# A change to a kernel

A Trainium2 kernel in Tile for eight cores. Each change is traced through the code before it is run; then its result is given, and at the end why.

## The inputs

From the reference program:

~~~python
kernel_name = 'mk_xattn_ffn_d2_seqx_r4_2d5f15'
~~~

The reference program's inputs, by name, type and shape, before any split over the cores:

~~~text
x: bfloat16 [8, 112, 1024]
ctx_4096: bfloat16 [8, 375, 1024]
mask_BxSxS2_ff0: bfloat16 [8, 112, 375]
L0_xattn_Wq: bfloat16 [1024, 1024]
L0_xattn_bq: bfloat16 [1024]
L0_xattn_Wk: bfloat16 [1024, 1024]
L0_xattn_bk: bfloat16 [1024]
L0_ffn_A: bfloat16 [4, 16, 1024]
L0_ffn_B: bfloat16 [4, 1024, 16]
L0_ffn_Wr: bfloat16 [4, 1024]
L1_xattn_wq: bfloat16 [1024, 4096]
L1_xattn_wk: bfloat16 [1024, 1024]
L1_xattn_wv: bfloat16 [1024, 1024]
L1_xattn_wo: bfloat16 [4096, 1024]
L1_ffn_route_w: bfloat16 [8, 1024]
L1_ffn_A: bfloat16 [8, 16, 1024]
L1_ffn_Bw: bfloat16 [8, 1024, 16]
~~~

## The kernel

This version passes the check below.

~~~python
import ml_dtypes
import numpy as np
import concourse.bass as bass
from concourse import mybir
from concourse.libnrt import PhysicalAddress, get_dma_mask_from_physical, logical_to_physical_core_id
F32 = mybir.dt.float32
BF16 = mybir.dt.bfloat16
ACT = mybir.ActivationFunctionType
ALU = mybir.AluOpType
AX = mybir.AxisListType
T = 112
S = 375
PC = 125
NC = 3
D = 1024
KD = 8
HQ = 32
HKV = 8
DK = 128
EPS = 1e-5
NEG = -3.0e38
def input_shard_spec():
    allc = ("core_a", "core_b", "hbm")
    return {
        "x": (allc, None, None),
        "ctx_4096": (allc, None, None),
        "mask_BxSxS2_ff0": (allc, None, None),
        "L0_xattn_Wq": (None, ("core_a", "core_b")),
        "L0_xattn_Wk": (None, "hbm"),
    }
def _rope_tables():
    inv = 1.0 / 10000.0 ** (np.arange(0, DK, 2, dtype=np.float32) / DK)
    ang = np.arange(S, dtype=np.float32)[None, :] * inv[:, None]
    cos = np.concatenate([np.cos(ang), np.cos(ang)], axis=0)
    sin = np.concatenate([-np.sin(ang), np.sin(ang)], axis=0)
    return cos.astype(ml_dtypes.bfloat16), sin.astype(ml_dtypes.bfloat16)
def kernel(tc, ins, outs):
    nc = tc.nc
    out = outs[0]
    cos_np, sin_np = _rope_tables()
    consts_d = nc.inline_tensor(np.concatenate([np.eye(128).astype(ml_dtypes.bfloat16), cos_np, sin_np], axis=1), name="consts_c")
    import contextlib
    with contextlib.ExitStack() as es:
        const = es.enter_context(tc.sbuf_pool(name="const", bufs=1))
        wpool = es.enter_context(tc.sbuf_pool(name="wpool", bufs=1))
        work = es.enter_context(tc.sbuf_pool(name="work", bufs=1))
        rot_ = es.enter_context(tc.sbuf_pool(name="rot", bufs=2))
        small = es.enter_context(tc.sbuf_pool(name="small", bufs=4))
        es.enter_context(tc.manual_schedule(engines={mybir.EngineType.PE, mybir.EngineType.SP}))
        psum = es.enter_context(tc.psum_pool(name="psum", bufs=1))
        def ps(tag, bufs, shape=None, dtype=F32):
            return psum.tile(shape or [128, 512], dtype, name=tag, tag=tag, bufs=bufs)
        nc.scalar.preload_act_table_set("natural_log_exp_and_others")
        consts = const.tile([128, 128 + 2 * S], BF16, name="consts")
        nc.scalar.dma_start(out=consts[:], in_=consts_d[:, :])
        ident, cos, sin = consts[:, 0:128], consts[:, 128:128 + S], consts[:, 128 + S:]
        ctx = const.tile([PC, NC, D], BF16, name="ctx")
        cin = ins["ctx_4096"][0].rearrange("(c p) d -> p c d", p=PC)
        for c in range(NC):
            nc.sync.dma_start(out=ctx[:, c, :], in_=cin[:, c, :])
        xs = const.tile([T, D], BF16, name="xs")
        wk_in = ins["L1_xattn_wk"][:, :].rearrange("(k p) n -> p k n", p=128)
        wv_in = ins["L1_xattn_wv"][:, :].rearrange("(k p) n -> p k n", p=128)
        wq_in = ins["L1_xattn_wq"][:, :].rearrange("(k p) n -> p k n", p=128)
        wo_in = ins["L1_xattn_wo"][:, :].rearrange("(h p) n -> p h n", p=128)
        wk0_in = ins["L0_xattn_Wk"][:, :].rearrange("(k p) n -> p k n", p=128)
        def wtile():
            return wpool.tile([128, KD, 512], BF16, name="w", tag="w", bufs=10)
        wk_t = [wtile(), wtile()]
        nc.sync.dma_start(out=wk_t[0][:, :, 0:256], in_=wk_in[:, :, 0:256])
        nc.sync.dma_start(out=xs[:], in_=ins["x"][0])
        wq0 = wpool.tile([128, KD, 256], BF16, name="wq0")
        nc.sync.dma_start(out=wq0[:], in_=ins["L0_xattn_Wq"][:, :].rearrange("(k p) n -> p k n", p=128))
        wk0 = wtile()
        for h in range(2):
            nc.sync.dma_start(out=wk0[:, :, h * 256:(h + 1) * 256], in_=wk0_in[:, :, h * 256:(h + 1) * 256])
        bqr = const.tile([KD, 128], BF16, name="bqr")
        nc.sync.dma_start(out=bqr[:], in_=ins["L0_xattn_bq"][:].rearrange("(k p) -> k p", p=128))
        nc.sync.dma_start(out=wk_t[0][:, :, 256:512], in_=wk_in[:, :, 256:512])
        nc.sync.dma_start(out=wk_t[1][:], in_=wk_in[:, :, 512:1024])
        ar0 = const.tile([68, D], BF16, name="ar0")
        nc.sync.dma_start(out=ar0[0:64, :], in_=ins["L0_ffn_A"][:, :, :].rearrange("e r f -> (e r) f"))
        nc.sync.dma_start(out=ar0[64:68, :], in_=ins["L0_ffn_Wr"][:, :])
        ones = const.tile([128, 128], BF16, name="ones")
        nc.vector.memset(ones[:], 1.0)
        inv_d = const.tile([128, 128], BF16, name="inv_d")
        nc.vector.memset(inv_d[:], 1.0 / D)
        def rsqrt(a):
            nc.scalar.activation(out=a, in_=a, func=ACT.Ln)
            nc.scalar.activation(out=a, in_=a, func=ACT.Exp, scale=-0.5)
        def ln_stats(src):
            st = small.tile([T, 2, nc.vector.BN_STATS_DIM], F32, name="st", tag="st")
            for h in range(2):
                nc.vector.bn_stats(out=st[:, h, :], in_=src[:, h * 512:(h + 1) * 512])
            mv = small.tile([T, 2], F32, name="mv", tag="mv")
            nc.vector.bn_aggr(out=mv[:], in_=st[:])
            rs = small.tile([T, 1], F32, name="rs", tag="rs")
            nc.vector.tensor_scalar(out=rs[:], in0=mv[:, 1:2], scalar1=EPS, scalar2=None, op0=ALU.add)
            rsqrt(rs[:])
            ln = rot_.tile([T, D], BF16, name="ln", tag="ln")
            for h in range(2):
                nc.vector.tensor_scalar(out=ln[:, h * 512:(h + 1) * 512], in0=src[:, h * 512:(h + 1) * 512],
                                        scalar1=mv[:, 0:1], scalar2=rs[:, 0:1], op0=ALU.subtract, op1=ALU.mult)
            return ln
        def ln_T(ln, tag):
            lt = work.tile([128, KD, T], BF16, name=tag)
            tp = ps("tp", 2, [128, KD, 128], BF16)
            for h in range(2):
                for k in range(h * 4, h * 4 + 4):
                    nc.tensor.transpose(tp[:, k, 0:T], ln[:, k * 128:(k + 1) * 128], ident[0:T, 0:T])
            nc.vector.tensor_copy(out=lt[:, 0:4, :], in_=tp[:, 0:4, 0:T])
            nc.scalar.copy(out=lt[:, 4:8, :], in_=tp[:, 4:8, 0:T])
            return lt
        def rope(dst, src, width, tab, cs, sn, eng):
            rt = rot_.tile([128, 512], BF16, name="rt", tag="rt")
            nc.scalar.copy(out=rt[0:64, 0:width], in_=src[64:128, 0:width])
            nc.scalar.copy(out=rt[64:128, 0:width], in_=src[0:64, 0:width])
            nc.vector.tensor_tensor(out=dst, in0=tab(src[:, 0:width], None), in1=tab(None, cs), op=ALU.mult)
            t2 = rot_.tile([128, 512], BF16, name="t2", tag="t2")
            eng.tensor_tensor(out=tab(t2[:, 0:width], None), in0=tab(rt[:, 0:width], None), in1=tab(None, sn), op=ALU.mult)
            nc.vector.tensor_tensor(out=dst, in0=dst, in1=tab(t2[:, 0:width], None), op=ALU.add)
        def warm(n):
            p = ps("s", 2)
            for _ in range(n):
                nc.tensor.matmul(p[:, 0:128], ones[:], ones[:], start=True, stop=True)
        warm(28)
        ct = const.tile([128, KD, S], BF16, name="ct")
        for c in range(NC):
            tp = ps("tp", 2, [128, KD, 128], BF16)
            for k in range(KD):
                nc.tensor.transpose(tp[:, k, 0:PC], ctx[:, c, k * 128:(k + 1) * 128], ident[0:PC, 0:PC])
            nc.scalar.copy(out=ct[:, 0:4, c * PC:(c + 1) * PC], in_=tp[:, 0:4, 0:PC])
            nc.vector.tensor_copy(out=ct[:, 4:8, c * PC:(c + 1) * PC], in_=tp[:, 4:8, 0:PC])
        ln = ln_stats(xs)
        warm(16)
        kT = [const.tile([128, S], BF16, name=f"kT{g}") for g in range(HKV)]
        def k_proj(g):
            p = ps("proj", 2)
            for k in range(KD):
                nc.tensor.matmul(p[:, 0:S], wk_t[g // 4][:, k, (g % 4) * 128:(g % 4 + 1) * 128], ct[:, k, :], start=k == 0, stop=k == KD - 1)
            rope(kT[g][:], p, S, lambda a, t: a if t is None else t, cos, sin, nc.vector)
        k_proj(0)
        k_proj(1)
        lt0 = ln_T(ln, "lt0")
        NM = 2 * 512 + 4
        msl = work.tile([128, NM], BF16, name="msl")
        tp = ps("tp", 2, [128, KD, 128], BF16)
        nc.tensor.transpose(tp[:, 0, 0:KD], bqr[:], ident[0:KD, 0:KD])
        bq = const.tile([128, KD], BF16, name="bq")
        nc.vector.tensor_copy(out=bq[:], in_=tp[:, 0, 0:KD])
        pm = [ps("proj", 2), ps("proj", 2)]
        def m_block(h, kk):
            for k in range(KD):
                nc.tensor.matmul(pm[kk][:, h * 256:(h + 1) * 256], wq0[:, k, kk * 128:(kk + 1) * 128],
                                 wk0[:, k, h * 256:(h + 1) * 256], start=k == 0, stop=k == KD - 1)
        m_block(0, 0)
        m_block(0, 1)
        m_block(1, 0)
        nc.scalar.copy(out=msl[:, 0:512], in_=pm[0][:])
        pb = ps("s", 2)
        for j in range(4):
            for k in range(KD):
                nc.tensor.matmul(pb[:, j:j + 1], wk0[:, k, j * 128:(j + 1) * 128], bq[:, k:k + 1], start=k == 0, stop=k == KD - 1)
        nc.vector.tensor_copy(out=msl[:, 1024:1028], in_=pb[:, 0:4])
        m_block(1, 1)
        nc.scalar.copy(out=msl[:, 512:768], in_=pm[1][:, 0:256])
        nc.vector.tensor_copy(out=msl[:, 768:1024], in_=pm[1][:, 256:512])
        mall = work.tile([128, 8, NM], BF16, name="mall", tag="big")
        with tc.collective(replica_groups=[list(range(8))], shared_outs=[mall[:]], sems=1) as cc:
            (recv,) = cc.sems
            inc = cc.remote_dma_broadcast_einops(mall[:], msl[:], remote_sem=recv, repeat="R p f -> S p R f")
            cc.wait_inc(recv, inc, acquire=[mall[:]])
        every = [work.tile([T, 7, 512], BF16, name=f"every{h}") for h in range(2)]
        mine = [work.tile([T, 512], BF16, name=f"mine{h}") for h in range(2)]
        wv_t = [wtile(), wtile()]
        nc.vector.tensor_copy(out=wv_t[0][0:1, 0, 0:1], in_=msl[0:1, 1023:1024])
        nc.sync.dma_start(out=wv_t[0][:, :, 0:256], in_=wv_in[:, :, 0:256])
        nc.sync.dma_start(out=wv_t[0][:, :, 256:512], in_=wv_in[:, :, 256:512])
        b0 = const.tile([128, 4, 8, 16], BF16, name="b0")
        nc.sync.dma_start(out=b0[:], in_=ins["L0_ffn_B"][:, :, :].rearrange("e (p j) r -> p e j r", p=128))
        nc.sync.dma_start(out=wv_t[1][:], in_=wv_in[:, :, 512:1024])
        mask = const.tile([T, S], BF16, name="mask")
        nc.sync.dma_start(out=mask[:], in_=ins["mask_BxSxS2_ff0"][0])
        a1 = const.tile([128, D], BF16, name="a1")
        rw1 = const.tile([8, D], BF16, name="rw1")
        b1 = const.tile([128, 8, 8, 16], BF16, name="b1")
        wq_t, wo_t = [], []
        def load_wq(g):
            t = wtile()
            nc.sync.dma_start(out=t[:], in_=wq_in[:, :, g * 512:(g + 1) * 512])
            wq_t.append(t)
        def load_wo(g):
            t = wtile()[:].rearrange("p (h a) n -> p h (a n)", a=2)
            nc.sync.dma_start(out=t, in_=wo_in[:, g * 4:(g + 1) * 4, :])
            wo_t.append(t)
        load_wq(0); load_wq(1)
        nc.sync.dma_start(out=a1[:], in_=ins["L1_ffn_A"][:, :, :].rearrange("e r f -> (e r) f"))
        nc.sync.dma_start(out=rw1[:], in_=ins["L1_ffn_route_w"][:, :])
        load_wq(2)
        nc.sync.dma_start(out=b1[:], in_=ins["L1_ffn_Bw"][:, :, :].rearrange("e (p j) r -> p e j r", p=128))
        for g in range(3, HKV):
            load_wo(g - 3); load_wq(g)
        for g in range(HKV - 3, HKV):
            load_wo(g)
        for g in range(2, HKV):
            k_proj(g)
        at0 = const.tile([128, KD, 69], BF16, name="at0")
        tp = ps("tp", 2, [128, KD, 128], BF16)
        for k in range(KD):
            nc.tensor.transpose(tp[:, k, 0:68], ar0[:, k * 128:(k + 1) * 128], ident[0:68, 0:68])
        nc.scalar.copy(out=at0[:, :, 0:68], in_=tp[:, :, 0:68])
        nc.vector.memset(at0[:, :, 68:69], 1.0 / D)
        b0p = const.tile([128, 8, 64], BF16, name="b0p")
        nc.gpsimd.tensor_copy(out=b0p[:].rearrange("p j (e r) -> p e j r", e=4), in_=b0[:])
        bt0 = const.tile([64, 128, KD], BF16, name="bt0")
        bt0f = bt0[:].rearrange("e p j -> e (p j)")
        b1p = const.tile([128, 8, 128], BF16, name="b1p")
        nc.gpsimd.tensor_copy(out=b1p[:].rearrange("p j (e r) -> p e j r", e=8), in_=b1[:])
        bt1 = const.tile([128, 128, KD], BF16, name="bt1")
        bt1f = bt1[:].rearrange("e p j -> e (p j)")
        def bt0_T():
            tp = ps("tp", 2, [128, KD, 128], BF16)
            for j in range(8):
                nc.tensor.transpose(tp[0:64, j, :], b0p[:, j, :], ident)
            nc.scalar.mul(out=bt0[:].rearrange("e p j -> e j p"), in_=tp[0:64, :, :], mul=4.0)
        vv = const.tile([PC, NC, D], BF16, name="vv")
        fill = []
        def v_half(h, c, part, box):
            def go():
                if part == 0:
                    box.append(ps("proj", 2))
                p = box[0]
                for k in range(part * 4, part * 4 + 4):
                    nc.tensor.matmul(p[0:PC, :], ct[:, k, c * PC:(c + 1) * PC], wv_t[h][:, k, :], start=k == 0, stop=k == KD - 1)
                if part == 1:
                    nc.scalar.copy(out=vv[:, c, h * 512:(h + 1) * 512], in_=p[0:PC, :])
            return go
        for h in range(2):
            for c in range(NC):
                box = []
                fill += [v_half(h, c, 0, box), v_half(h, c, 1, box)]
        def filler(n):
            for _ in range(n):
                if fill:
                    fill.pop(0)()
        qb = work.tile([128, KD], F32, name="qb")
        for h in range(2):
            nc.vector.tensor_copy(out=qb[:, h * 4:(h + 1) * 4], in_=mall[:, h, 1024:1028])
        q0T = work.tile([128, KD, T], BF16, name="q0T")
        for j in range(KD):
            p = ps("s", 2)
            for k in range(KD):
                col = (k % 2) * 512 + (j % 4) * 128
                nc.tensor.matmul(p[:, 0:T], mall[:, (k // 2) * 2 + j // 4, col:col + 128], lt0[:, k, :],
                                 start=k == 0, stop=k == KD - 1)
            if j % 2:
                nc.vector.tensor_scalar(out=q0T[:, j, :], in0=p[:, 0:T], scalar1=qb[:, j:j + 1], scalar2=None, op0=ALU.add)
            else:
                nc.scalar.activation(out=q0T[:, j, :], in_=p[:, 0:T], func=ACT.Identity, bias=qb[:, j:j + 1])
        accs = [ps("acc", 2, [128, 4, T]), ps("acc", 2, [128, 4, T])]
        for k in range(KD):
            nc.tensor.matmul(accs[k // 4][:, k % 4, :], xs[:, k * 128:(k + 1) * 128], ident[0:T, 0:T], start=k % 4 == 0, stop=False)
        p = ps("s", 2)
        for j in range(KD):
            nc.tensor.matmul(p[0:T, 0:S], q0T[:, j, :], ct[:, j, :], start=j == 0, stop=j == KD - 1)
        nm = small.tile([T, 1], F32, name="nm", tag="nm")
        nc.vector.tensor_reduce(out=nm[:], in_=p[0:T, 0:S], axis=AX.X, op=ALU.max, negate=True)
        sc0 = 1.0 / 32.0
        nc.vector.tensor_scalar(out=nm[:], in0=nm[:], scalar1=sc0, scalar2=None, op0=ALU.mult)
        pr = rot_.tile([T, S], BF16, name="pr", tag="pr", bufs=8)
        sm = small.tile([T, 1], F32, name="sm", tag="sm", bufs=8)
        nc.scalar.activation(out=pr[:], in_=p[0:T, 0:S], func=ACT.Exp, bias=nm[:, 0:1], scale=sc0, accum_out=sm[:])
        rc = small.tile([T, 1], F32, name="rc", tag="rc", bufs=8)
        nc.vector.reciprocal(out=rc[:], in_=sm[:])
        nc.vector.tensor_scalar(out=pr[:], in0=pr[:], scalar1=rc[:, 0:1], scalar2=None, op0=ALU.mult)
        filler(2)
        tp = ps("tp", 2, [128, KD, 128], BF16)
        for c in range(NC):
            nc.tensor.transpose(tp[0:PC, c, 0:T], pr[:, c * PC:(c + 1) * PC], ident[0:T, 0:T])
        prT = work.tile([PC, NC, T], BF16, name="prT")
        nc.vector.tensor_copy(out=prT[:], in_=tp[0:PC, 0:NC, 0:T])
        bt0_T()
        for k in range(KD):
            for c in range(NC):
                nc.tensor.matmul(accs[k // 4][:, k % 4, :], ctx[:, c, k * 128:(k + 1) * 128], prT[:, c, :], start=False, stop=c == NC - 1 and k % 4 == 3)
        def evac_sq(tag):
            xT = work.tile([128, KD, T], BF16, name="xT" + tag, tag="xT")
            sq = work.tile([128, KD, T], BF16, name="sq" + tag, tag="sq")
            for b in range(2):
                nc.vector.tensor_copy(out=xT[:, b * 4:(b + 1) * 4, :], in_=accs[b][:])
                nc.scalar.activation(out=sq[:, b * 4:(b + 1) * 4, :], in_=accs[b][:], func=ACT.Square)
            return xT, sq
        csn0 = const.tile([T, 68], F32, name="csn0")
        xT, sq = evac_sq("a")
        filler(1)
        p = ps("s", 2)
        for k in range(KD):
            nc.tensor.matmul(p[0:T, 0:68], ones[:, 0:T], at0[:, k, 0:68], start=k == 0, stop=k == KD - 1)
        nc.scalar.mul(out=csn0[:], in_=p[0:T, 0:68], mul=-1.0)
        p = ps("s", 2)
        p2 = ps("s", 2)
        for b in range(2):
            for k in range(b * 4, b * 4 + 4):
                nc.tensor.matmul(p[0:T, 0:69], xT[:, k, :], at0[:, k, :], start=k == 0, stop=k == KD - 1)
            for k in range(b * 4, b * 4 + 4):
                nc.tensor.matmul(p2[0:T, 0:1], sq[:, k, :], inv_d[:, 0:1], start=k == 0, stop=k == KD - 1)
        mn = work.tile([T, 1], F32, name="mn")
        nc.vector.tensor_copy(out=mn[:], in_=p[0:T, 68:69])
        rs = work.tile([T, 1], F32, name="rs0")
        nc.vector.scalar_tensor_tensor(out=rs[:], in0=mn[:], scalar=mn[:, 0:1], in1=p2[0:T, 0:1], op0=ALU.mult, op1=ALU.subtract)
        nc.vector.tensor_scalar(out=rs[:], in0=rs[:], scalar1=-1.0, scalar2=EPS, op0=ALU.mult, op1=ALU.add)
        rsqrt(rs[:])
        lg = work.tile([T, 8], F32, name="lg")
        nc.vector.memset(lg[:], NEG)
        nc.vector.scalar_tensor_tensor(out=lg[:, 0:4], in0=csn0[:, 64:68], scalar=mn[:, 0:1], in1=p[0:T, 64:68], op0=ALU.mult, op1=ALU.add)
        top = work.tile([T, 8], F32, name="top")
        nc.vector.max(out=top[:], in_=lg[:])
        mu0 = work.tile([T, 64], F32, name="mu0")
        nc.vector.scalar_tensor_tensor(out=mu0[:], in0=csn0[:, 0:64], scalar=mn[:, 0:1], in1=p[0:T, 0:64], op0=ALU.mult, op1=ALU.add)
        ntop = work.tile([T, 1], F32, name="ntop")
        nc.vector.tensor_scalar(out=ntop[:], in0=top[:, 0:1], scalar1=rs[:, 0:1], scalar2=-1.0, op0=ALU.mult, op1=ALU.mult)
        ge = work.tile([T, 4], F32, name="ge")
        nc.scalar.activation(out=ge[:], in_=lg[:, 0:4], func=ACT.Exp, bias=ntop[:, 0:1], scale=rs[:, 0:1])
        gs = work.tile([T, 1], F32, name="gs")
        gate = work.tile([T, 4], F32, name="gate")
        nc.vector.scalar_tensor_tensor(out=gate[:], in0=lg[:, 0:4], scalar=top[:, 1:2], in1=ge[:],
                                       op0=ALU.is_ge, op1=ALU.mult, accum_out=gs[:])
        nc.vector.reciprocal(out=gs[:], in_=gs[:])
        nc.vector.tensor_scalar(out=gate[:], in0=gate[:], scalar1=gs[:, 0:1], scalar2=rs[:, 0:1], op0=ALU.mult, op1=ALU.mult)
        gm = work.tile([T, 4, 16], BF16, name="gm")
        nc.vector.tensor_tensor(out=gm[:], in0=mu0[:].rearrange("t (e r) -> t e r", r=16),
                                in1=gate[:].unsqueeze(2).to_broadcast([T, 4, 16]), op=ALU.mult)
        filler(2)
        tp = ps("tp", 2, [128, KD, 128], BF16)
        nc.tensor.transpose(tp[0:64, 0, 0:T], gm[:].rearrange("t e r -> t (e r)"), ident[0:T, 0:T])
        gmT = work.tile([64, T], BF16, name="gmT")
        nc.vector.tensor_copy(out=gmT[:], in_=tp[0:64, 0, 0:T])
        for k in range(KD):
            nc.tensor.matmul(accs[k // 4][:, k % 4, :], bt0f[:, k * 128:(k + 1) * 128], gmT[:], start=False, stop=k % 4 == 3, skip_group_check=True)
        xT, sq = evac_sq("b")
        filler(1)
        p = ps("s", 2)
        for k in range(KD):
            nc.tensor.matmul(p[:, 0:T], inv_d[:], xT[:, k, :], start=k == 0, stop=k == KD - 1)
        mnb = work.tile([128, T], F32, name="mnb")
        nc.scalar.copy(out=mnb[:], in_=p[:, 0:T])
        p2 = ps("s", 2)
        for k in range(KD):
            nc.tensor.matmul(p2[:, 0:T], inv_d[:], sq[:, k, :], start=k == 0, stop=k == KD - 1)
        lt2 = work.tile([128, KD, T], BF16, name="lt2")
        for b in range(2):
            nc.vector.tensor_tensor(out=lt2[:, b * 4:(b + 1) * 4, :], in0=accs[b][:], in1=mnb[:].unsqueeze(1).to_broadcast([128, 4, T]), op=ALU.subtract)
        m2 = work.tile([128, T], F32, name="m2")
        nc.scalar.activation(out=m2[:], in_=mnb[:], func=ACT.Square)
        rsb = work.tile([128, T], F32, name="rsb")
        nc.vector.scalar_tensor_tensor(out=rsb[:], in0=p2[:, 0:T], scalar=EPS, in1=m2[:], op0=ALU.add, op1=ALU.subtract)
        rsqrt(rsb[:])
        cosq = work.tile([128, T], BF16, name="cosq")
        nc.vector.tensor_tensor(out=cosq[:], in0=cos[:, 0:T], in1=rsb[:], op=ALU.mult)
        sinq = work.tile([128, T], BF16, name="sinq")
        nc.vector.tensor_tensor(out=sinq[:], in0=sin[:, 0:T], in1=rsb[:], op=ALU.mult)
        filler(2)
        msk = const.tile([T, S], F32, name="msk")
        nc.gpsimd.tensor_scalar(out=msk[:], in0=mask[:], scalar1=float(np.sqrt(DK)), scalar2=None, op0=ALU.mult)
        isq = float(1.0 / np.sqrt(DK))
        def tab(a, t):
            if t is None:
                return a.rearrange("p (h t) -> p h t", h=4)
            return t[:, 0:T].unsqueeze(1).to_broadcast([128, 4, T])
        qT, oT = {}, {}
        def q_parts(g):
            box = []
            def part(i):
                def go():
                    if i == 0:
                        box.append(ps("proj", 2))
                    p = box[0]
                    for k in range(KD):
                        nc.tensor.matmul(p[:, i * T:(i + 1) * T], wq_t[g][:, k, i * 128:(i + 1) * 128], lt2[:, k, :],
                                         start=k == 0, stop=k == KD - 1)
                    if i == 3:
                        qT[g] = rot_.tile([128, 4, T], BF16, name="qT", tag="qT", bufs=3)
                        rope(qT[g][:], p, 4 * T, tab, cosq, sinq, nc.gpsimd)
                return go
            return [part(i) for i in range(4)]
        def wo_mm(g, i, k, last=False):
            nc.tensor.matmul(accs[k // 4][:, k % 4, :], wo_t[g][:, i, k * 128:(k + 1) * 128], oT[g][:, i * T:(i + 1) * T],
                             start=False, stop=last, skip_group_check=True)
        def wo_parts(g):
            return [lambda i=i: [wo_mm(g, i, k) for k in range(KD)] for i in range(4)]
        for f in q_parts(0) + q_parts(1):
            f()
        at1 = const.tile([128, KD, 137], BF16, name="at1")
        csn = const.tile([T, 136], F32, name="csn")
        def at1_T():
            tp = ps("tp", 2, [128, KD, 128], BF16)
            for k in range(KD):
                nc.tensor.transpose(tp[:, k, :], a1[:, k * 128:(k + 1) * 128], ident)
            nc.scalar.copy(out=at1[:, :, 0:128], in_=tp[:])
        def rw1_T():
            tp = ps("tp", 2, [128, KD, 128], BF16)
            for k in range(KD):
                nc.tensor.transpose(tp[:, k, 0:8], rw1[:, k * 128:(k + 1) * 128], ident[0:8, 0:8])
            nc.scalar.copy(out=at1[:, :, 128:136], in_=tp[:, :, 0:8])
            nc.vector.memset(at1[:, :, 136:137], 1.0 / D)
        def bt1_T():
            tp = ps("tp", 2, [128, KD, 128], BF16)
            for j in range(8):
                nc.tensor.transpose(tp[:, j, :], b1p[:, j, :], ident)
            nc.scalar.copy(out=bt1[:].rearrange("e p j -> e j p"), in_=tp[:])
        def colsum():
            p = ps("s", 2)
            for k in range(KD):
                nc.tensor.matmul(p[0:T, 0:136], ones[:, 0:T], at1[:, k, 0:136], start=k == 0, stop=k == KD - 1)
            nc.scalar.mul(out=csn[:], in_=p[0:T, 0:136], mul=-1.0)
        prs, pT, box_o = {}, {}, {}
        def s_head(g, i):
            s = ps("s", 2)
            nc.tensor.matmul(s[0:T, 0:S], qT[g][:, i, :], kT[g][:], start=True, stop=True)
            nmx = small.tile([T, 1], F32, name="nmx", tag="nmx", bufs=8)
            nc.vector.tensor_tensor_reduce(out=s[0:T, 0:S], in0=s[0:T, 0:S], in1=msk[:], scale=-isq, scalar=3.0e38,
                                           op0=ALU.add, op1=ALU.min, accum_out=nmx[:])
            pr = rot_.tile([T, S], BF16, name="pr", tag="pr", bufs=8)
            sm = small.tile([T, 1], F32, name="sm", tag="sm", bufs=8)
            nc.scalar.activation(out=pr[:], in_=s[0:T, 0:S], func=ACT.Exp, bias=nmx[:, 0:1], scale=-1.0, accum_out=sm[:])
            rc = small.tile([T, 1], F32, name="rc", tag="rc", bufs=8)
            nc.vector.reciprocal(out=rc[:], in_=sm[:])
            nc.vector.tensor_scalar(out=pr[:], in0=pr[:], scalar1=rc[:, 0:1], scalar2=None, op0=ALU.mult)
            prs[g, i] = pr
        def t_chunk(g, c):
            if c == 0:
                pT[g] = rot_.tile([PC, NC, 4 * T], BF16, name="pT", tag="pT")
            tp = ps("tp", 2, [128, 1024], BF16)
            for i in range(4):
                nc.tensor.transpose(tp[0:PC, i * T:(i + 1) * T], prs[g, i][:, c * PC:(c + 1) * PC], ident[0:T, 0:T])
            if c == 1:
                nc.vector.tensor_copy(out=pT[g][:, c, :], in_=tp[0:PC, 0:4 * T])
            else:
                nc.scalar.copy(out=pT[g][:, c, :], in_=tp[0:PC, 0:4 * T])
        def av(g):
            o = ps("proj", 2)
            for c in range(NC):
                nc.tensor.matmul(o[:, 0:4 * T], vv[:, c, g * 128:(g + 1) * 128], pT[g][:, c, :], start=c == 0, stop=c == NC - 1)
            oT[g] = rot_.tile([128, 4 * T], BF16, name="oT", tag="oT", bufs=3)
            nc.scalar.copy(out=oT[g][:], in_=o[:, 0:4 * T])
        extra = [at1_T, rw1_T, bt1_T, colsum]
        for g in range(HKV):
            qp = q_parts(g + 2) if g + 2 < HKV else []
            wp = wo_parts(g - 2) if g >= 2 else []
            for i in range(4):
                s_head(g, i)
                if g:
                    if i == 1:
                        t_chunk(g - 1, 0); t_chunk(g - 1, 1)
                    elif i == 2:
                        t_chunk(g - 1, 2)
                    elif i == 3:
                        av(g - 1)
                else:
                    filler(1)
                if qp:
                    qp[i]()
                if wp:
                    wp[i]()
                elif g == 1:
                    extra[i]()
        g = HKV - 1
        for f in wo_parts(g - 1):
            f()
        for c in range(NC):
            t_chunk(g, c)
        av(g)
        for b in range(2):
            for i in range(4):
                for k in range(b * 4, b * 4 + 4):
                    wo_mm(g, i, k, last=i == 3 and k % 4 == 3)
        x3T, sq = evac_sq("c")
        p = ps("s", 2)
        p2 = ps("s", 2)
        for b in range(2):
            for k in range(b * 4, b * 4 + 4):
                nc.tensor.matmul(p[0:T, 0:137], x3T[:, k, :], at1[:, k, :], start=k == 0, stop=k == KD - 1)
            for k in range(b * 4, b * 4 + 4):
                nc.tensor.matmul(p2[0:T, 0:1], sq[:, k, :], inv_d[:, 0:1], start=k == 0, stop=k == KD - 1)
        st2 = work.tile([T, 1], F32, name="st2")
        nc.vector.tensor_copy(out=st2[:], in_=p[0:T, 136:137])
        mu = work.tile([T, 136], F32, name="mu")
        nc.vector.scalar_tensor_tensor(out=mu[:], in0=csn[:], scalar=st2[:, 0:1], in1=p[0:T, 0:136], op0=ALU.mult, op1=ALU.add)
        top1 = work.tile([T, 1], F32, name="top1")
        nc.vector.tensor_reduce(out=top1[:], in_=mu[:, 128:136], axis=AX.X, op=ALU.max)
        nv = work.tile([T, 1], F32, name="nv")
        nc.vector.scalar_tensor_tensor(out=nv[:], in0=st2[:], scalar=st2[:, 0:1], in1=p2[0:T, 0:1], op0=ALU.mult, op1=ALU.subtract)
        nc.vector.tensor_scalar(out=nv[:], in0=nv[:], scalar1=-1.0, scalar2=EPS, op0=ALU.mult, op1=ALU.add)
        nc.vector.reciprocal(out=nv[:], in_=nv[:])
        gate1 = work.tile([T, 8], F32, name="gate1")
        nc.vector.scalar_tensor_tensor(out=gate1[:], in0=mu[:, 128:136], scalar=top1[:, 0:1], in1=mu[:, 128:136], op0=ALU.is_ge, op1=ALU.mult)
        gm1 = work.tile([T, 8, 16], BF16, name="gm1")
        nc.vector.scalar_tensor_tensor(out=gm1[:], in0=mu[:, 0:128].rearrange("t (e r) -> t e r", r=16), scalar=nv[:, 0:1],
                                       in1=gate1[:].unsqueeze(2).to_broadcast([T, 8, 16]), op0=ALU.mult, op1=ALU.mult)
        y = [ps("proj", 2), ps("proj", 2)]
        for k in range(KD):
            nc.tensor.matmul(y[k // 4][0:T, (k % 4) * 128:(k % 4 + 1) * 128], x3T[:, k, :], ident, start=k % 4 == 0, stop=False)
        tp = ps("tp", 2, [128, KD, 128], BF16)
        nc.tensor.transpose(tp[:, 0, 0:T], gm1[:].rearrange("t e r -> t (e r)"), ident[0:T, 0:T])
        gmT1 = work.tile([128, T], BF16, name="gmT1")
        nc.vector.tensor_copy(out=gmT1[:], in_=tp[:, 0, 0:T])
        with tc.collective(replica_groups=[list(range(8))], shared_outs=[e[:] for e in every], sems=2) as cc:
            for h in range(2):
                nc.tensor.matmul(y[h][0:T, :], gmT1[:], bt1f[:, h * 512:(h + 1) * 512], start=False, stop=True)
                if h:
                    nc.scalar.copy(out=mine[h][:], in_=y[h][0:T, :])
                else:
                    nc.vector.tensor_copy(out=mine[h][:], in_=y[h][0:T, :])
            for arm in tc.SwitchCoreId([mybir.EngineType.Pool, mybir.EngineType.SP], n=256):
                rank = arm.logical % 8
                root = logical_to_physical_core_id(arm.logical - rank, arm.node_id_4, trn_type="TRN2")
                pa = PhysicalAddress.from_phys(root)
                masks = [get_dma_mask_from_physical(logical_to_physical_core_id(arm.logical - rank + r, arm.node_id_4, trn_type="TRN2"), root)
                         for r in range(8)]
                if rank == 0:
                    cc.wait_entry_barrier(synchronizes=[e[:] for e in every])
                    for h in range(2):
                        cc.wait_inc(cc.sems[h], sum(bin(m).count("1") for m in masks[1:]), acquire=[every[h][:]])
                    for h in range(2):
                        nc.sync.dma_start(out=out[0, :, h * 512:(h + 1) * 512], in_=mine[h][:])
                        nc.sync.dma_start(out=out[1:8, :, h * 512:(h + 1) * 512].rearrange("b t d -> t b d"), in_=every[h][:])
                else:
                    for h in range(2):
                        cc.remote_dma(every[h][:, rank - 1, :], mine[h][:], remote_sem=cc.sems[h],
                                      pid=pa.pnc, routing_id=pa.rid, dma_engine_mask=masks[rank])
~~~

## The check

Each version is built for the chip and then run in the instruction-level simulator with its race detector on. The run must end, and the outputs must be finite and agree with the reference within bounds. A version can fail by a data race, a semaphore race, a deadlock, NaN or inf, wrong values, a read of memory that it has not written, or a refusal by the build. The simulator fills memory that was never written with NaN and refuses most reads of bytes that still belong to an earlier tile. Tile gives a tile its slot at its first write; tiles of one tag take their slots in the order in which the code first writes them, while other ready work may be reordered; a deadlock over slots is found when the kernel is built. The race detector takes semaphore waits and drains, with what follows from them, as order. Queue order serves between TensorE's matmuls and transposes, except in the row-tile case below; on another engine it does not order a compute instruction's write after an earlier compute instruction's read, whatever the distance. It also counts as data races, when nothing orders them, two engines on one PSUM bank and 32-partition quadrant, reads included; two matmuls from different row tiles of one tiling mode into one bank and quadrant; and two Pool instructions in which different Q7 cores both read or both write the same 16 partitions, the cores being counted from each operand's start partition. A wait on an engine's compute instruction covers its earlier compute instructions. Most reads of SBUF or PSUM bytes last written under another tensor's name are refused, padding included.

## Change 1, to the kernel above

~~~diff
--- before.py
+++ after.py
@@ -81,6 +81,14 @@
         ar0 = const.tile([68, D], BF16, name="ar0")
         nc.sync.dma_start(out=ar0[0:64, :], in_=ins["L0_ffn_A"][:, :, :].rearrange("e r f -> (e r) f"))
         nc.sync.dma_start(out=ar0[64:68, :], in_=ins["L0_ffn_Wr"][:, :])
+        b0 = const.tile([128, 4, 8, 16], BF16, name="b0")
+        nc.sync.dma_start(out=b0[:], in_=ins["L0_ffn_B"][:, :, :].rearrange("e (p j) r -> p e j r", p=128))
+        a1 = const.tile([128, D], BF16, name="a1")
+        nc.sync.dma_start(out=a1[:], in_=ins["L1_ffn_A"][:, :, :].rearrange("e r f -> (e r) f"))
+        rw1 = const.tile([8, D], BF16, name="rw1")
+        nc.sync.dma_start(out=rw1[:], in_=ins["L1_ffn_route_w"][:, :])
+        b1 = const.tile([128, 8, 8, 16], BF16, name="b1")
+        nc.sync.dma_start(out=b1[:], in_=ins["L1_ffn_Bw"][:, :, :].rearrange("e (p j) r -> p e j r", p=128))
         ones = const.tile([128, 128], BF16, name="ones")
         nc.vector.memset(ones[:], 1.0)
         inv_d = const.tile([128, 128], BF16, name="inv_d")
@@ -108,8 +116,7 @@
             for h in range(2):
                 for k in range(h * 4, h * 4 + 4):
                     nc.tensor.transpose(tp[:, k, 0:T], ln[:, k * 128:(k + 1) * 128], ident[0:T, 0:T])
-            nc.vector.tensor_copy(out=lt[:, 0:4, :], in_=tp[:, 0:4, 0:T])
-            nc.scalar.copy(out=lt[:, 4:8, :], in_=tp[:, 4:8, 0:T])
+            nc.vector.tensor_copy(out=lt[:], in_=tp[:, :, 0:T])
             return lt
         def rope(dst, src, width, tab, cs, sn, eng):
             rt = rot_.tile([128, 512], BF16, name="rt", tag="rt")
@@ -129,8 +136,10 @@
             tp = ps("tp", 2, [128, KD, 128], BF16)
             for k in range(KD):
                 nc.tensor.transpose(tp[:, k, 0:PC], ctx[:, c, k * 128:(k + 1) * 128], ident[0:PC, 0:PC])
-            nc.scalar.copy(out=ct[:, 0:4, c * PC:(c + 1) * PC], in_=tp[:, 0:4, 0:PC])
-            nc.vector.tensor_copy(out=ct[:, 4:8, c * PC:(c + 1) * PC], in_=tp[:, 4:8, 0:PC])
+            if c == 1:
+                nc.vector.tensor_copy(out=ct[:, :, c * PC:(c + 1) * PC], in_=tp[:, :, 0:PC])
+            else:
+                nc.scalar.copy(out=ct[:, :, c * PC:(c + 1) * PC], in_=tp[:, :, 0:PC])
         ln = ln_stats(xs)
         warm(16)
         kT = [const.tile([128, S], BF16, name=f"kT{g}") for g in range(HKV)]
@@ -141,20 +150,20 @@
             rope(kT[g][:], p, S, lambda a, t: a if t is None else t, cos, sin, nc.vector)
         k_proj(0)
         k_proj(1)
-        lt0 = ln_T(ln, "lt0")
         NM = 2 * 512 + 4
         msl = work.tile([128, NM], BF16, name="msl")
+        pm = [ps("proj", 2), ps("proj", 2)]
+        def m_block(h, kk):
+            for k in range(KD):
+                nc.tensor.matmul(pm[kk][:, h * 256:(h + 1) * 256], wq0[:, k, kk * 128:(kk + 1) * 128],
+                                 wk0[:, k, h * 256:(h + 1) * 256], start=k == 0, stop=k == KD - 1)
+        m_block(0, 0)
+        m_block(0, 1)
+        lt0 = ln_T(ln, "lt0")
         tp = ps("tp", 2, [128, KD, 128], BF16)
         nc.tensor.transpose(tp[:, 0, 0:KD], bqr[:], ident[0:KD, 0:KD])
         bq = const.tile([128, KD], BF16, name="bq")
         nc.vector.tensor_copy(out=bq[:], in_=tp[:, 0, 0:KD])
-        pm = [ps("proj", 2), ps("proj", 2)]
-        def m_block(h, kk):
-            for k in range(KD):
-                nc.tensor.matmul(pm[kk][:, h * 256:(h + 1) * 256], wq0[:, k, kk * 128:(kk + 1) * 128],
-                                 wk0[:, k, h * 256:(h + 1) * 256], start=k == 0, stop=k == KD - 1)
-        m_block(0, 0)
-        m_block(0, 1)
         m_block(1, 0)
         nc.scalar.copy(out=msl[:, 0:512], in_=pm[0][:])
         pb = ps("s", 2)
@@ -163,27 +172,21 @@
                 nc.tensor.matmul(pb[:, j:j + 1], wk0[:, k, j * 128:(j + 1) * 128], bq[:, k:k + 1], start=k == 0, stop=k == KD - 1)
         nc.vector.tensor_copy(out=msl[:, 1024:1028], in_=pb[:, 0:4])
         m_block(1, 1)
-        nc.scalar.copy(out=msl[:, 512:768], in_=pm[1][:, 0:256])
-        nc.vector.tensor_copy(out=msl[:, 768:1024], in_=pm[1][:, 256:512])
+        nc.scalar.copy(out=msl[:, 512:1024], in_=pm[1][:])
         mall = work.tile([128, 8, NM], BF16, name="mall", tag="big")
         with tc.collective(replica_groups=[list(range(8))], shared_outs=[mall[:]], sems=1) as cc:
             (recv,) = cc.sems
             inc = cc.remote_dma_broadcast_einops(mall[:], msl[:], remote_sem=recv, repeat="R p f -> S p R f")
             cc.wait_inc(recv, inc, acquire=[mall[:]])
-        every = [work.tile([T, 7, 512], BF16, name=f"every{h}") for h in range(2)]
-        mine = [work.tile([T, 512], BF16, name=f"mine{h}") for h in range(2)]
+        every = [work.tile([T, 7, 256], BF16, name=f"every{h}") for h in range(4)]
+        mine = [work.tile([T, 256], BF16, name=f"mine{h}") for h in range(4)]
         wv_t = [wtile(), wtile()]
         nc.vector.tensor_copy(out=wv_t[0][0:1, 0, 0:1], in_=msl[0:1, 1023:1024])
         nc.sync.dma_start(out=wv_t[0][:, :, 0:256], in_=wv_in[:, :, 0:256])
         nc.sync.dma_start(out=wv_t[0][:, :, 256:512], in_=wv_in[:, :, 256:512])
-        b0 = const.tile([128, 4, 8, 16], BF16, name="b0")
-        nc.sync.dma_start(out=b0[:], in_=ins["L0_ffn_B"][:, :, :].rearrange("e (p j) r -> p e j r", p=128))
         nc.sync.dma_start(out=wv_t[1][:], in_=wv_in[:, :, 512:1024])
         mask = const.tile([T, S], BF16, name="mask")
         nc.sync.dma_start(out=mask[:], in_=ins["mask_BxSxS2_ff0"][0])
-        a1 = const.tile([128, D], BF16, name="a1")
-        rw1 = const.tile([8, D], BF16, name="rw1")
-        b1 = const.tile([128, 8, 8, 16], BF16, name="b1")
         wq_t, wo_t = [], []
         def load_wq(g):
             t = wtile()
@@ -193,16 +196,12 @@
             t = wtile()[:].rearrange("p (h a) n -> p h (a n)", a=2)
             nc.sync.dma_start(out=t, in_=wo_in[:, g * 4:(g + 1) * 4, :])
             wo_t.append(t)
-        load_wq(0); load_wq(1)
-        nc.sync.dma_start(out=a1[:], in_=ins["L1_ffn_A"][:, :, :].rearrange("e r f -> (e r) f"))
-        nc.sync.dma_start(out=rw1[:], in_=ins["L1_ffn_route_w"][:, :])
-        load_wq(2)
-        nc.sync.dma_start(out=b1[:], in_=ins["L1_ffn_Bw"][:, :, :].rearrange("e (p j) r -> p e j r", p=128))
+        load_wq(0); load_wq(1); load_wq(2)
         for g in range(3, HKV):
             load_wo(g - 3); load_wq(g)
         for g in range(HKV - 3, HKV):
             load_wo(g)
-        for g in range(2, HKV):
+        for g in range(2, 6):
             k_proj(g)
         at0 = const.tile([128, KD, 69], BF16, name="at0")
         tp = ps("tp", 2, [128, KD, 128], BF16)
@@ -223,6 +222,39 @@
             for j in range(8):
                 nc.tensor.transpose(tp[0:64, j, :], b0p[:, j, :], ident)
             nc.scalar.mul(out=bt0[:].rearrange("e p j -> e j p"), in_=tp[0:64, :, :], mul=4.0)
+        at1 = const.tile([128, KD, 137], BF16, name="at1")
+        csn = const.tile([T, 136], F32, name="csn")
+        def at1_T():
+            tp = ps("tp", 2, [128, KD, 128], BF16)
+            for k in range(KD):
+                nc.tensor.transpose(tp[:, k, :], a1[:, k * 128:(k + 1) * 128], ident)
+            nc.scalar.copy(out=at1[:, :, 0:128], in_=tp[:])
+        def rw1_T():
+            tp = ps("tp", 2, [128, KD, 128], BF16)
+            for k in range(KD):
+                nc.tensor.transpose(tp[:, k, 0:8], rw1[:, k * 128:(k + 1) * 128], ident[0:8, 0:8])
+            nc.scalar.copy(out=at1[:, :, 128:136], in_=tp[:, :, 0:8])
+            nc.vector.memset(at1[:, :, 136:137], 1.0 / D)
+        def bt1_T():
+            tp = ps("tp", 2, [128, KD, 128], BF16)
+            for j in range(8):
+                nc.tensor.transpose(tp[:, j, :], b1p[:, j, :], ident)
+            nc.scalar.copy(out=bt1[:].rearrange("e p j -> e j p"), in_=tp[:])
+        def colsum():
+            p = ps("s", 2)
+            for k in range(KD):
+                nc.tensor.matmul(p[0:T, 0:136], ones[:, 0:T], at1[:, k, 0:136], start=k == 0, stop=k == KD - 1)
+            nc.scalar.mul(out=csn[:], in_=p[0:T, 0:136], mul=-1.0)
+        at1_T()
+        rw1_T()
+        bt0_T()
+        bt1_T()
+        colsum()
+        csn0 = const.tile([T, 68], F32, name="csn0")
+        p = ps("s", 2)
+        for k in range(KD):
+            nc.tensor.matmul(p[0:T, 0:68], ones[:, 0:T], at0[:, k, 0:68], start=k == 0, stop=k == KD - 1)
+        nc.scalar.mul(out=csn0[:], in_=p[0:T, 0:68], mul=-1.0)
         vv = const.tile([PC, NC, D], BF16, name="vv")
         fill = []
         def v_half(h, c, part, box):
@@ -245,18 +277,15 @@
                     fill.pop(0)()
         qb = work.tile([128, KD], F32, name="qb")
         for h in range(2):
-            nc.vector.tensor_copy(out=qb[:, h * 4:(h + 1) * 4], in_=mall[:, h, 1024:1028])
+            nc.gpsimd.tensor_copy(out=qb[:, h * 4:(h + 1) * 4], in_=mall[:, h, 1024:1028])
         q0T = work.tile([128, KD, T], BF16, name="q0T")
-        for j in range(KD):
-            p = ps("s", 2)
-            for k in range(KD):
-                col = (k % 2) * 512 + (j % 4) * 128
-                nc.tensor.matmul(p[:, 0:T], mall[:, (k // 2) * 2 + j // 4, col:col + 128], lt0[:, k, :],
-                                 start=k == 0, stop=k == KD - 1)
-            if j % 2:
-                nc.vector.tensor_scalar(out=q0T[:, j, :], in0=p[:, 0:T], scalar1=qb[:, j:j + 1], scalar2=None, op0=ALU.add)
-            else:
-                nc.scalar.activation(out=q0T[:, j, :], in_=p[:, 0:T], func=ACT.Identity, bias=qb[:, j:j + 1])
+        for h in range(2):
+            p = ps("s", 2, [128, 4, T])
+            for j in range(4):
+                for k in range(KD):
+                    col = (k % 2) * 512 + j * 128
+                    nc.tensor.matmul(p[:, j, :], mall[:, (k // 2) * 2 + h, col:col + 128], lt0[:, k, :], start=k == 0, stop=k == KD - 1)
+            nc.vector.tensor_tensor(out=q0T[:, h * 4:(h + 1) * 4, :], in0=p[:], in1=qb[:, h * 4:(h + 1) * 4].unsqueeze(2).to_broadcast([128, 4, T]), op=ALU.add)
         accs = [ps("acc", 2, [128, 4, T]), ps("acc", 2, [128, 4, T])]
         for k in range(KD):
             nc.tensor.matmul(accs[k // 4][:, k % 4, :], xs[:, k * 128:(k + 1) * 128], ident[0:T, 0:T], start=k % 4 == 0, stop=False)
@@ -279,7 +308,7 @@
             nc.tensor.transpose(tp[0:PC, c, 0:T], pr[:, c * PC:(c + 1) * PC], ident[0:T, 0:T])
         prT = work.tile([PC, NC, T], BF16, name="prT")
         nc.vector.tensor_copy(out=prT[:], in_=tp[0:PC, 0:NC, 0:T])
-        bt0_T()
+        filler(1)
         for k in range(KD):
             for c in range(NC):
                 nc.tensor.matmul(accs[k // 4][:, k % 4, :], ctx[:, c, k * 128:(k + 1) * 128], prT[:, c, :], start=False, stop=c == NC - 1 and k % 4 == 3)
@@ -290,13 +319,8 @@
                 nc.vector.tensor_copy(out=xT[:, b * 4:(b + 1) * 4, :], in_=accs[b][:])
                 nc.scalar.activation(out=sq[:, b * 4:(b + 1) * 4, :], in_=accs[b][:], func=ACT.Square)
             return xT, sq
-        csn0 = const.tile([T, 68], F32, name="csn0")
         xT, sq = evac_sq("a")
         filler(1)
-        p = ps("s", 2)
-        for k in range(KD):
-            nc.tensor.matmul(p[0:T, 0:68], ones[:, 0:T], at0[:, k, 0:68], start=k == 0, stop=k == KD - 1)
-        nc.scalar.mul(out=csn0[:], in_=p[0:T, 0:68], mul=-1.0)
         p = ps("s", 2)
         p2 = ps("s", 2)
         for b in range(2):
@@ -330,7 +354,7 @@
         gm = work.tile([T, 4, 16], BF16, name="gm")
         nc.vector.tensor_tensor(out=gm[:], in0=mu0[:].rearrange("t (e r) -> t e r", r=16),
                                 in1=gate[:].unsqueeze(2).to_broadcast([T, 4, 16]), op=ALU.mult)
-        filler(2)
+        filler(3)
         tp = ps("tp", 2, [128, KD, 128], BF16)
         nc.tensor.transpose(tp[0:64, 0, 0:T], gm[:].rearrange("t e r -> t (e r)"), ident[0:T, 0:T])
         gmT = work.tile([64, T], BF16, name="gmT")
@@ -380,7 +404,7 @@
                                          start=k == 0, stop=k == KD - 1)
                     if i == 3:
                         qT[g] = rot_.tile([128, 4, T], BF16, name="qT", tag="qT", bufs=3)
-                        rope(qT[g][:], p, 4 * T, tab, cosq, sinq, nc.gpsimd)
+                        rope(qT[g][:], p, 4 * T, tab, cosq, sinq, nc.gpsimd if g else nc.vector)
                 return go
             return [part(i) for i in range(4)]
         def wo_mm(g, i, k, last=False):
@@ -390,29 +414,6 @@
             return [lambda i=i: [wo_mm(g, i, k) for k in range(KD)] for i in range(4)]
         for f in q_parts(0) + q_parts(1):
             f()
-        at1 = const.tile([128, KD, 137], BF16, name="at1")
-        csn = const.tile([T, 136], F32, name="csn")
-        def at1_T():
-            tp = ps("tp", 2, [128, KD, 128], BF16)
-            for k in range(KD):
-                nc.tensor.transpose(tp[:, k, :], a1[:, k * 128:(k + 1) * 128], ident)
-            nc.scalar.copy(out=at1[:, :, 0:128], in_=tp[:])
-        def rw1_T():
-            tp = ps("tp", 2, [128, KD, 128], BF16)
-            for k in range(KD):
-                nc.tensor.transpose(tp[:, k, 0:8], rw1[:, k * 128:(k + 1) * 128], ident[0:8, 0:8])
-            nc.scalar.copy(out=at1[:, :, 128:136], in_=tp[:, :, 0:8])
-            nc.vector.memset(at1[:, :, 136:137], 1.0 / D)
-        def bt1_T():
-            tp = ps("tp", 2, [128, KD, 128], BF16)
-            for j in range(8):
-                nc.tensor.transpose(tp[:, j, :], b1p[:, j, :], ident)
-            nc.scalar.copy(out=bt1[:].rearrange("e p j -> e j p"), in_=tp[:])
-        def colsum():
-            p = ps("s", 2)
-            for k in range(KD):
-                nc.tensor.matmul(p[0:T, 0:136], ones[:, 0:T], at1[:, k, 0:136], start=k == 0, stop=k == KD - 1)
-            nc.scalar.mul(out=csn[:], in_=p[0:T, 0:136], mul=-1.0)
         prs, pT, box_o = {}, {}, {}
         def s_head(g, i):
             s = ps("s", 2)
@@ -443,10 +444,13 @@
                 nc.tensor.matmul(o[:, 0:4 * T], vv[:, c, g * 128:(g + 1) * 128], pT[g][:, c, :], start=c == 0, stop=c == NC - 1)
             oT[g] = rot_.tile([128, 4 * T], BF16, name="oT", tag="oT", bufs=3)
             nc.scalar.copy(out=oT[g][:], in_=o[:, 0:4 * T])
-        extra = [at1_T, rw1_T, bt1_T, colsum]
+        wo_queue = [f for g in range(HKV - 1) for f in wo_parts(g)]
+        def wo(n):
+            for _ in range(n):
+                wo_queue.pop(0)()
+        plan = {2: (0, 1, 1, 1), 3: (0, 1, 1, 1), 4: (0, 1, 1, 1), 5: (0, 1, 1, 1), 6: (1, 2, 2, 1), 7: (1, 2, 1, 1)}
         for g in range(HKV):
             qp = q_parts(g + 2) if g + 2 < HKV else []
-            wp = wo_parts(g - 2) if g >= 2 else []
             for i in range(4):
                 s_head(g, i)
                 if g:
@@ -456,20 +460,22 @@
                         t_chunk(g - 1, 2)
                     elif i == 3:
                         av(g - 1)
-                else:
-                    filler(1)
                 if qp:
                     qp[i]()
-                if wp:
-                    wp[i]()
-                elif g == 1:
-                    extra[i]()
+                if g == 0 and i in (1, 2):
+                    k_proj(5 + i)
+                elif g < 2:
+                    filler(1)
+                else:
+                    wo(plan[g][i])
         g = HKV - 1
-        for f in wo_parts(g - 1):
-            f()
-        for c in range(NC):
-            t_chunk(g, c)
+        wo(3)
+        t_chunk(g, 0); t_chunk(g, 1)
+        wo(1)
+        t_chunk(g, 2)
+        wo(1)
         av(g)
+        wo(len(wo_queue))
         for b in range(2):
             for i in range(4):
                 for k in range(b * 4, b * 4 + 4):
@@ -482,14 +488,13 @@
                 nc.tensor.matmul(p[0:T, 0:137], x3T[:, k, :], at1[:, k, :], start=k == 0, stop=k == KD - 1)
             for k in range(b * 4, b * 4 + 4):
                 nc.tensor.matmul(p2[0:T, 0:1], sq[:, k, :], inv_d[:, 0:1], start=k == 0, stop=k == KD - 1)
-        st2 = work.tile([T, 1], F32, name="st2")
-        nc.vector.tensor_copy(out=st2[:], in_=p[0:T, 136:137])
+        st2 = p[0:T, 136:137]
         mu = work.tile([T, 136], F32, name="mu")
-        nc.vector.scalar_tensor_tensor(out=mu[:], in0=csn[:], scalar=st2[:, 0:1], in1=p[0:T, 0:136], op0=ALU.mult, op1=ALU.add)
+        nc.vector.scalar_tensor_tensor(out=mu[:], in0=csn[:], scalar=st2, in1=p[0:T, 0:136], op0=ALU.mult, op1=ALU.add)
         top1 = work.tile([T, 1], F32, name="top1")
         nc.vector.tensor_reduce(out=top1[:], in_=mu[:, 128:136], axis=AX.X, op=ALU.max)
         nv = work.tile([T, 1], F32, name="nv")
-        nc.vector.scalar_tensor_tensor(out=nv[:], in0=st2[:], scalar=st2[:, 0:1], in1=p2[0:T, 0:1], op0=ALU.mult, op1=ALU.subtract)
+        nc.vector.scalar_tensor_tensor(out=nv[:], in0=st2, scalar=st2, in1=p2[0:T, 0:1], op0=ALU.mult, op1=ALU.subtract)
         nc.vector.tensor_scalar(out=nv[:], in0=nv[:], scalar1=-1.0, scalar2=EPS, op0=ALU.mult, op1=ALU.add)
         nc.vector.reciprocal(out=nv[:], in_=nv[:])
         gate1 = work.tile([T, 8], F32, name="gate1")
@@ -504,13 +509,14 @@
         nc.tensor.transpose(tp[:, 0, 0:T], gm1[:].rearrange("t e r -> t (e r)"), ident[0:T, 0:T])
         gmT1 = work.tile([128, T], BF16, name="gmT1")
         nc.vector.tensor_copy(out=gmT1[:], in_=tp[:, 0, 0:T])
-        with tc.collective(replica_groups=[list(range(8))], shared_outs=[e[:] for e in every], sems=2) as cc:
+        with tc.collective(replica_groups=[list(range(8))], shared_outs=[e[:] for e in every], sems=4) as cc:
             for h in range(2):
                 nc.tensor.matmul(y[h][0:T, :], gmT1[:], bt1f[:, h * 512:(h + 1) * 512], start=False, stop=True)
-                if h:
-                    nc.scalar.copy(out=mine[h][:], in_=y[h][0:T, :])
-                else:
-                    nc.vector.tensor_copy(out=mine[h][:], in_=y[h][0:T, :])
+                for q in range(2):
+                    if h:
+                        nc.vector.tensor_copy(out=mine[2 * h + q][:], in_=y[h][0:T, q * 256:(q + 1) * 256])
+                    else:
+                        nc.scalar.copy(out=mine[2 * h + q][:], in_=y[h][0:T, q * 256:(q + 1) * 256])
             for arm in tc.SwitchCoreId([mybir.EngineType.Pool, mybir.EngineType.SP], n=256):
                 rank = arm.logical % 8
                 root = logical_to_physical_core_id(arm.logical - rank, arm.node_id_4, trn_type="TRN2")
@@ -519,12 +525,12 @@
                          for r in range(8)]
                 if rank == 0:
                     cc.wait_entry_barrier(synchronizes=[e[:] for e in every])
-                    for h in range(2):
+                    for h in range(4):
                         cc.wait_inc(cc.sems[h], sum(bin(m).count("1") for m in masks[1:]), acquire=[every[h][:]])
-                    for h in range(2):
-                        nc.sync.dma_start(out=out[0, :, h * 512:(h + 1) * 512], in_=mine[h][:])
-                        nc.sync.dma_start(out=out[1:8, :, h * 512:(h + 1) * 512].rearrange("b t d -> t b d"), in_=every[h][:])
+                    for h in range(4):
+                        nc.sync.dma_start(out=out[0, :, h * 256:(h + 1) * 256], in_=mine[h][:])
+                        nc.sync.dma_start(out=out[1:8, :, h * 256:(h + 1) * 256].rearrange("b t d -> t b d"), in_=every[h][:])
                 else:
-                    for h in range(2):
+                    for h in range(4):
                         cc.remote_dma(every[h][:, rank - 1, :], mine[h][:], remote_sem=cc.sems[h],
                                       pid=pa.pnc, routing_id=pa.rid, dma_engine_mask=masks[rank])
~~~

### Trace

Step 1. The hunks in order.
- Loads of `b0`, `a1`, `rw1`, `b1` move up the SP queue, before `ones`.
- `ln_T` drains its `tp` bank with one Vector copy. The `ct` loop drains each `tp` bank with one engine per chunk.
- `pm` and the first two `m_block` calls move ahead of `ln_T` (tags `proj`, `tp`).
- `msl[:, 512:1024]` gets one Scalar copy.
- `every` and `mine` become four tiles of 256 columns, with `sems=4`.
- The early `k_proj` loop now covers only g = 2..5; 6 and 7 move into the main loop.
- `at1_T`, `rw1_T`, `bt0_T`, `bt1_T`, `colsum` and `csn0` move before `vv` (tags `tp`, `s`).
- `qb` is copied on Pool. `q0T` comes from two `s` tiles [128, 4, T].
- Fillers become 2, 1, 1, 3, 1, 2 before the main loop.
- The rope for g = 0 uses Vector.
- `wo_queue` and `plan` replace `wp`, with a new tail.
- `st2` becomes a PSUM slice.

Step 2. Moved loads. `b0`, `a1`, `rw1`, `b1` are constant tiles with no slot wait, and each is allocated where it is loaded. `b0p` and `b1p` are written by Pool copies that stand before the calls of `bt0_T` and `bt1_T`. `colsum` reads `at1[:, k, 0:136]`: columns 0:128 come from `at1_T`, 128:136 from `rw1_T`. Column 136 is memset in `rw1_T` for the later 137-column matmul. Every byte has a writer.

Step 3. Drains. `tp[:, :, 0:T]` is read by one engine after eight transposes, and all eight k slices are written. In `msl`, columns 512:1024 are read from `pm[1]` after `m_block(1, 1)`. `wv_t[0][0:1, 0, 0:1]` still reads column 1023, which that Scalar copy writes. Nothing is left unwritten.

Step 4. Does moving `pm` past `ln_T` block? `k_proj(0)` and `k_proj(1)` have ended their matmuls and their ropes free both `proj` slots. `pm` takes both, and the drains at `msl` release them before `k_proj(2)`. `ln_T` uses only `tp`. No cycle arises here.

Step 5. `q0T`. A [128, 4, 112] fp32 tile is 1792 bytes, within one bank. The four groups run one after another, so a later `start` only clears bits of closed groups. The add takes one PSUM input and one broadcast SBUF input on Vector. Pool reads only SBUF for `qb`. Legal.

Step 6. `w` slots, 10 of them. The tiles in order are wk_t0, wk_t1, wk0, wv0, wv1, wq0, wq1, wq2, wo0, wq3, then wo1, wq4, and so on. In a rotating order wq4 would take wk_t1's slot, which is freed after `k_proj(7)`, planned at g = 0, i = 2. `wq_t[4]` is first read by `q_parts(4)` at g = 2. SP holds nothing behind it that `k_proj(6)` or `k_proj(7)` needs. The weight ring does not cycle.

Step 7. `wo_queue` has 28 entries. `plan` pops 3 in each of g = 2..5 (12), 6 at g = 6 (18) and 5 at g = 7 (23); the tail pops 3 + 1 + 1 = 28.
First trip: g = 2, i = 1 pops entry 0 on `oT[0]`, written at g = 1, i = 3.
Middle: g = 4, i = 3 pops entry 8 on `oT[2]`, written at g = 3.
Late: the tail's entries 23..27 read `oT[5]` and `oT[6]`, and `av(6)` ran at g = 7, i = 3.
With `bufs=3`, `av(3)` at g = 4 needs entries 0..3 done, and 8 are. `av(7)` needs entries 16..19, and 28 are done. This ring holds.

Step 8. Fillers. `fill` has 12 entries: for each (h, c), part 0 opens a `proj` tile and part 1 closes it. Before the main loop 2 + 1 + 1 + 3 + 1 + 2 = 10 are popped. The odd places leave a tile open only until the next filler: entry 2 opens and entry 3 closes, entry 6 opens and entry 7 closes. Entries 10 and 11 remain, which are parts 0 and 1 of (h = 1, c = 2).

Step 9. `proj` in the main loop at g = 0, with two slots. Is there a point with three open tiles?
- i = 0: `qp[0]()` runs `box.append(ps("proj", 2))` for `q_parts(2)` and writes slot one. Then `elif g < 2: filler(1)` pops entry 10, where `if part == 0: box.append(ps("proj", 2))` opens the second tile and writes k = 0..3.
- i = 1: `qp[1]()` continues the first tile. Then `if g == 0 and i in (1, 2): k_proj(5 + i)` calls `k_proj(6)`, whose `p = ps("proj", 2)` is a third tile.

When are the two held tiles released? The q tile is still written by `qp[2]` and `qp[3]`, and read by the `rope` under `if i == 3`. The v tile is still written by part 1 (k = 4..7) and read by the Scalar copy into `vv`; entry 11 is popped only at i = 3. Both stand after `k_proj(6)` in code.

Step 10. Could TensorE take those later matmuls first? `tc.manual_schedule(engines={mybir.EngineType.PE, mybir.EngineType.SP})` keeps PE in the written order, and tiles of one tag are first written in code order. `k_proj(6)`'s first matmul therefore waits for a slot that only later PE matmuls can release. The cycle closes on every schedule. In the old loop, `filler(1)` at i = 1 closed the v tile, and no third `proj` tile was opened there.

Step 11. `st2 = p[0:T, 136:137]`. For `mu` it is a pointer scalar beside one PSUM tensor, and the Trainium skill's PSUM page does not count pointer scalars. For `nv`, `in0=st2` and `in1=p2[0:T, 0:1]` are two PSUM tensor inputs. That page allows at most one, and says the second is read as zeros with no error reported. Then `nv` is finite or not, but wrong: the square mean drops out and the difference becomes the squared mean alone. Whether a builder check refuses the instruction is not shown in the printed lines.

Step 12. Final collective. Four semaphores match four `every` tiles; rank 0 waits on each, and the other ranks send four transfers of [T, 256]. `out` columns h * 256 cover 0:1024. The two 256-column copies of one `y[h]` run on one engine. Consistent.

Step 13. Weighing. Two faults stand: the `proj` cycle at `k_proj(6)`, certain on every schedule and met when slots are assigned, and the two PSUM inputs of `nv`. The second would come earlier only if the builder rejects it as the instruction is made, which nothing printed shows. The forecast is a deadlock over `proj` slots, found at the build.

Verdict before the run: it deadlocks (chance of passing: 3 in 100).

### Result

The version deadlocked.

~~~text
concourse.bass_interp.DeadlockException: Deadlock detected!
Tile proj_972 (needed by I-973, InstMatmult from kernel.py::149) is waiting for a slot of tag 'proj' (without tag= or offset=, a tile's tag is its name) of pool 'psum' (bufs=2); all of that tag's slots are held by proj_940, proj_949.
Tile w_407 (needed by I-408, InstDMACopy from kernel.py::193) is waiting for a slot of tag 'w' (without tag= or offset=, a tile's tag is its name) of pool 'wpool' (bufs=10); all of that tag's slots are held by w_123, w_380, w_391, w_393, w_395, w_397, w_399, w_401, w_403, w_405.
If the tiles on a line above must be live at the same time, raise bufs= for their tag or give some of them another tag.
~~~

## Trying a fix

Steps 9 and 10 found it: proj_972, wanted by matmul I-973, is `k_proj(6)`'s tile; proj_940 and proj_949 are the q and v tiles. The w_407 line only follows that stall. Keys must run before the filler pair. Step 11's `nv` operand needs SBUF too.

~~~diff
--- before.py
+++ after.py
@@ -463,6 +463,6 @@
                 if qp:
                     qp[i]()
-                if g == 0 and i in (1, 2):
-                    k_proj(5 + i)
+                if g == 0 and i < 2:
+                    k_proj(6 + i)
                 elif g < 2:
                     filler(1)
@@ -489,5 +489,7 @@
             for k in range(b * 4, b * 4 + 4):
                 nc.tensor.matmul(p2[0:T, 0:1], sq[:, k, :], inv_d[:, 0:1], start=k == 0, stop=k == KD - 1)
-        st2 = p[0:T, 136:137]
+        st2_t = work.tile([T, 1], F32, name="st2")
+        nc.vector.tensor_copy(out=st2_t[:], in_=p[0:T, 136:137])
+        st2 = st2_t[:]
         mu = work.tile([T, 136], F32, name="mu")
         nc.vector.scalar_tensor_tensor(out=mu[:], in0=csn[:], scalar=st2, in1=p[0:T, 0:136], op0=ALU.mult, op1=ALU.add)
~~~

At g = 0 the q tile holds one `proj` slot; `k_proj(6)` and `k_proj(7)` use the other in turn, then fillers 10 and 11 open and close the v tile. Never are three open. `wk_t[1]` and `wv_t[1]` are released for the weight loads. `nv` has one PSUM tensor. The new copy costs 4 bytes per partition. The remaining risk is a hidden fault in the wide `q0T` drain, the Pool copies or the four-part collective. Chance of passing: 86 in 100.

The patched version passed the check.

The run confirms that the slot cycle is gone, and no hidden fault showed; the patched version was not run on a chip. The patch cures the fault for the check. "Keys must run before the filler pair" is too strong: by the printed order, fillers at i = 0 and 1 with `k_proj` at 2 and 3 would also hold at most two tiles, though no run tried it. The copy gives up the change's direct PSUM `st2`, for `mu` as well, where only `nv` had two PSUM tensors. Neither edit was tested alone. The copy's 4 bytes per partition are its data only; Tile pads the slot to 32 bytes.

## Why change 1 failed

The rule that decides the case is that a slot stays held until its tile's last use, while PE keeps the written order. So a tile whose first write is a PE matmul may not wait for a slot that only later PE matmuls can release. It comes from `tc.manual_schedule(...)`, `bufs=2` and the message. Before the change `k_proj(6)` and `k_proj(7)` ran ahead of the loop, and no third `proj` tile stood between the v tile's two fillers.

Step 11's rule, from the Trainium skill's PSUM page, is separate: of two PSUM tensor inputs in one Vector instruction the second reads as zeros. No run tested it alone.

On a chip. The build stops while the instructions are being ordered, so no program exists and nothing reaches a chip.

The trace in hindsight. Steps 9 and 10 decided it. Step 6 is false on the ring: "wq4 would take wk_t1's slot". By the message's numbering, w_380 is likely `wv_t[1]` and w_391 wq2, since wq0 and wq1 were last read before the loop; so wq4 is likely w_399 and holds a slot while w_123, likely `wk_t[1]`, holds its own, and the waiter w_407 is likely wq6. The step's list also follows the tile() calls, while slots go at the first write, and `wk0` is first written before `wk_t[1]`. "The weight ring does not cycle" is true of its own cause, but w_407 does wait. The counts 10 fillers and 28 `wo` entries recount correctly.

Step 11's two PSUM inputs of `nv` are gone in the patched version: `st2` is an SBUF copy, and only `p2[0:T, 0:1]` is a PSUM tensor. In the unpatched version no refusal of that instruction was reported, and the build stopped at the deadlock, so its values were never computed in a run.

To carry over. When work is moved on an engine that keeps the written order, count at each step the open tiles of each shared tag. Where they hold all of the tag's slots, check that no new tile of that tag is needed before the instructions that let one of them go.
